# A change to a kernel

A Trainium2 kernel in raw Bass. Each change is traced through the code before it is run; then its result is given, and at the end why.

## The inputs

From the reference program:

~~~python
kernel_name = 'mk_conv_preact_d4_conv_nhwc768_r4_536b5c'
~~~

The reference program's inputs, by name, type and shape:

~~~text
x: float32 [1, 16, 16, 192]
L0_conv_qkv_w: float32 [192, 576]
L0_conv_qkv_b: float32 [576]
L0_conv_proj_w: float32 [192, 192]
L0_conv_proj_b: float32 [192]
L0_conv_rel_pos_h: float32 [31, 16]
L0_conv_rel_pos_w: float32 [31, 16]
L1_conv_wq: float32 [192, 192]
L1_conv_bq: float32 [192]
L1_conv_wk: float32 [192, 192]
L1_conv_bk: float32 [192]
L1_conv_wv: float32 [192, 192]
L1_conv_bv: float32 [192]
L1_conv_wo: float32 [192, 192]
L1_conv_bo: float32 [192]
L1_conv_attn_biases: float32 [12, 2]
L1_conv_ln1_g: float32 [192]
L1_conv_ln1_b: float32 [192]
L1_conv_ln3_g: float32 [192]
L1_conv_ln3_b: float32 [192]
L1_conv_w1: float32 [192, 768]
L1_conv_b1: float32 [768]
L1_conv_w2: float32 [768, 192]
L1_conv_b2: float32 [192]
L2_conv_registers: float32 [16, 192]
L2_conv_qkv_w: float32 [576, 192]
L2_conv_qkv_b: float32 [576]
L2_conv_out_w: float32 [192, 192]
L2_conv_out_b: float32 [192]
L3_conv_qkv_w: float32 [576, 192]
L3_conv_qkv_b: float32 [576]
L3_conv_proj_w: float32 [192, 192]
L3_conv_proj_b: float32 [192]
L3_conv_rel_pos_h: float32 [63, 16]
L3_conv_rel_pos_w: float32 [63, 16]
~~~

## The kernel

This version passes the check below. Parts that the changes do not touch are left out, as marked.

~~~python
from contextlib import ExitStack
import numpy as np
import concourse.bass as bass
from concourse import mybir
from concourse.alu_op_type import AluOpType as ALU
ACT = mybir.ActivationFunctionType
AX = mybir.AxisListType
F32 = mybir.dt.float32
F32R = mybir.dt.float32r
BF16 = mybir.dt.bfloat16
SIDE = 16
T = SIDE * SIDE
C = 192
CC = 96
NC = C // CC
HD = 16
NH = C // HD
HPC = CC // HD
P = 128
NG = 3
GH = 4
NPR = 6
DMA_WARM = (16, 0, 0, 20)
EARLY = 2
AFTER_MAXIMA = (8, 9)
MOVED_AFTER = {0: (2,), 3: (4, 6), 6: (8,), 7: (10,)}
NREG = 16
FF = 768
FM = FF // P
KEY0 = NREG
REG1 = KEY0 + T
KW = REG1 + 32
REACH = (SIDE // 2 + 3) * SIDE
WINDOW = NREG + REACH
GN_GROUP = C // 32
GN_EPS = 1e-5
LN_EPS = 1e-5
NREL = 2 * SIDE - 1
QK_SCALE = HD ** -0.5
MASKED = -2.0 ** 100
LAYERS = 4
REL_LAYERS = (0, 3)
TURNED = HD // 2 * HPC
KEYS_AT = 64
PACKED = KEYS_AT + TURNED
Q2 = NG * P
BLOCKS = 7
FREE = P - BLOCKS * HD
Q_HIGH, Q_LOW, Q_AGAIN, ROW_HIGH, COL_HIGH, ROW_LOW, COL_LOW = range(BLOCKS)
VEC = {name: 2 * n for n, name in enumerate(
    [f"bk{l}" for l in range(LAYERS)] + ["bkp"]
    + [f"{v}{l}" for l in range(LAYERS) for v in ("bq", "bo")] + ["bqp", "ln1g", "ln1b", "ln3g", "ln3b", "b2"])}
SCALED = ("w0", "w2", "w1", "wp", "w3")
def build(nc, a, out):
    with ExitStack() as ctx:
        def sb(name, shape, dt=F32):
            return ctx.enter_context(nc.sbuf_tensor(name, shape, dt))
        def key_column(l):
            return Q2 if l in REL_LAYERS else C
        def rows_of(stack, block, first=0, last=T):
            return stack[FREE + block:P:BLOCKS, :, first:last]
        def ps(name, shape):
            return ctx.enter_context(nc.psum_tensor(name, shape, F32))
        X = sb("X", [CC, NC, T])
        XN = sb("XN", [CC, NC, T])
        FL = sb("FL", [CC, NC, T])
        DV = sb("DV", [CC, NC, T])
        SQ = sb("SQ", [CC, NC, T])
        EPS = sb("EPS", [P, 1])
        ONES = sb("ONES", [1, P])
        VE = sb("VE", [CC, T])
        Y0 = sb("Y0", [CC, T])
        YN = sb("YN", [CC, T])
        QF = sb("QF", [CC, NC, T])
        KF = sb("KF", [CC, NC, T])
        QH = sb("QH", [CC, NC, T], F32R)
        QL = sb("QL", [CC, NC, T], F32R)
        KH = sb("KH", [CC, NC, T], F32R)
        KL = sb("KL", [CC, NC, T], F32R)
        QHL = sb("QHL", [P, NG, T], F32R)
        RF = {part: sb(f"RF{part}", [TURNED, NC, T]) for part in "qk"}
        RH = sb("RH", [P, NG, T], F32R)
        RL = sb("RL", [P, NG, T], F32R)
        QS = [sb(f"QS{i}", [P, NH, T], F32R) for i in range(2)]
        KS = sb("KS", [P, NH, KW], F32R)
        VX = sb("VX", [P, 2, NH, 32])
        VR = sb("VR", [P, NH, 32])
        PR = sb("PR", [P, NPR, 2 * T])
        PG = [sb(f"PG{i}", [P, T]) for i in range(2)]
        NM = [sb(f"NM{i}", [P, 2, P], F32R) for i in range(2)]
        TURNED_U = sb("TURNED_U", [P, T // 32, 32])
        TURNED_O = sb("TURNED_O", [P, T // 32, 32])
        RD = sb("RD", [P, T // 32, 1])
        O = [sb(f"O{i}", [P, T]) for i in range(NG)]
        SUMS = sb("SUMS", [CC, NC, 2])
        SQUARED = sb("SQUARED", [CC, NC, T])
        GM = sb("GM", [CC, NC, 2])
        GT = sb("GT", [CC, 6, NC])
        WQKV = [sb(f"WQKV{l}", [CC, NC, key_column(l) + 2 * C]) for l in range(LAYERS)]
        WP = sb("WP", [CC, NC, NC * PACKED])
        WO = [sb(f"WO{l}", [P, NG, C]) for l in range(LAYERS)]
        VB = sb("VB", [P, LAYERS, C])
# ... lines 103 to 105 left out
        VECS = sb("VECS", [PACKED, 2 * len(VEC)])
        QBIAS = sb("QBIAS", [P, len(REL_LAYERS), NG])
        RELT = sb("RELT", [P, 4, GH * 32])
        RELH = sb("RELH", [P, 4, GH * 32], F32R)
        RELL = sb("RELL", [P, 4, GH * 32], F32R)
        ROPE = sb("ROPE", [PACKED, 2, T])
        GAVG = sb("GAVG", [CC, CC])
        ONESC = sb("ONESC", [CC, CC])
        HOT = sb("HOT", [P, T])
        PCOL = sb("PCOL", [P, 3])
        ABT = sb("ABT", [P, 2, NH])
        ABH = sb("ABH", [P, 2, NH], F32R)
        ABL = sb("ABL", [P, 2, NH])
        ABS = sb("ABS", [P, 3, NH])
        REGT = sb("REGT", [CC, NC, P])
        KRF = sb("KRF", [CC, NC, NREG])
        KRH = sb("KRH", [CC, NC, NREG], F32R)
        KRL = sb("KRL", [CC, NC, NREG], F32R)
        VRB = sb("VRB", [P, C])
        WARM = sb("WARM", [P, 512], BF16)
        IDF = sb("IDF", [P, P])
        IDR = sb("IDR", [P, P], F32R)
        RINGS = [[ps(f"RING{r}{i}", [P, 512]) for i in range(2)] for r in range(2)]
        PA = ps("PA", [P, 512])
        PB = ps("PB", [P, 512])
        PC = [ps(f"PC{i}", [P, 512]) for i in range(2)]
        def hidden(m):
            return PR[:, m // 2, m % 2 * T:(m % 2 + 1) * T]
        RING_OF = {"q": 1, "w": 1, "vr": 1, "r": 1, "e": 1, "f": 1}
        MAXIMA = [PB, RINGS[0][1], RINGS[0][0]]
        def ring_order(l):
            found = [("q", l, 0), ("w", l, 0)] if l in REL_LAYERS else []
            found += [("vr", 0, 0)] if l == 0 else []
            for h in range(NH):
                if l == 2 and h in (EARLY, GH, NH - 2):
                    found.append(("r", l, h // GH))
                if h not in AFTER_MAXIMA:
                    found.append(("e", l, h))
            if l == 1:
                found += [("f", l, m) for m in range(FM // 2)]
            return found
        def readers(kind, l, i):
            return {"e": [("probs", i + 1)], "r": [("reg probs", i + 1)],
                    "f": [("hid", 2 * i + 2)], "q": [("ql", NG)], "w": [("rel l", 4)], "vr": [("vr", 1)]}[kind]
# ... lines 150 to 154 left out
        def rel_bank(l, w, b):
            if w == 0:
                return PC[b]
            return slot("w", l, 0) if b else PA
        def rel_psum(l, w, b):
            terms = rel_bank(l, w, b)[0:64, 0:NG * P]
            if w == 0:
                return terms.rearrange("p (r g c) -> p g r c", r=SIDE // 2, g=NG)
            return terms.rearrange("p (c g r) -> p g r c", c=SIDE // 2, g=NG)
        def q_psum(l, g):
            return PA[:, g * T:(g + 1) * T] if g < 2 else slot("q", l, 0)[:, 0:T]
        def chunk_psum(part, l, i):
            bank = PA if part == "q" else PB
            if l not in REL_LAYERS:
                return (PC[part == "k"] if i else bank)[0:CC, 0:T]
            return bank[0:CC, i * T:(i + 1) * T]
        def swapped_rows(part):
            return slice(KEYS_AT, PACKED) if part == "k" else slice(0, TURNED)
        def swapped_psum(i):
            return (PC[0] if i else PA)[0:PACKED, T:2 * T]
        def rel_part(tile, w, b):
            if w == 0:
                return tile[0:64, :, :].rearrange("p g (b r c) -> p b g r c", b=2, r=SIDE // 2)[:, b]
            return tile[64:128, :, :].rearrange("p g (r b c) -> p b g r c", r=SIDE, b=2)[:, b]
        def reach(l, k):
            if l != 2:
                return slice(0, T)
            return slice(T - REACH, T) if k else slice(0, REACH)
        def half(tile, l, k):
            n = REACH if l == 2 else T
            return tile[:, k * n:(k + 1) * n]
        def exponents(l, h):
            return RINGS[0][h % 2] if h in AFTER_MAXIMA else slot("e", l, h)
        def slot(*use):
            return RINGS[RING_OF[use[0]]][number[use] % 2]
        loads = [("x", X, "xT"), ("gavg", GAVG, "gavg"), ("vecs", VECS, "vecs"), ("w0", WQKV[0], "w0"),
                 ("qbias", QBIAS, "qbias"), ("relt", RELT, "relt"), ("vb", VB, "vb"), ("w2", WQKV[2], "w2"), ("regt", REGT, "regt")]
        loads += [("pcol", PCOL, "pcol"), ("wo0", WO[0], "wo0"),
                 ("hot", HOT, "hot"), ("abt", ABT, "abt")]
        later_loads = [
                 ("w1", WQKV[1], "w1"), ("wp", WP, "wp"),
                 ("rope", ROPE, "rope"), ("wo1", WO[1], "wo1"), ("ff1", W1, "ff1"), ("ff2", W2, "ff2"),
                 ("b1", B1, "b1"), ("wo2", WO[2], "wo2"), ("w3", WQKV[3], "w3"), ("wo3", WO[3], "wo3")]
        names = [f"{name} loaded" for name, _, _ in loads + later_loads]
        names += ["ident", "backgrounds", "warm", "keys zero", "act chain", "dve chain", "pool chain", "hot rows",
                  "zero rows", "kr psum", "kr f", "kr parts", "kr stack", "vr psum", "vr", "ab cols",
                  "ab rows", "mask rows", "k scaled", "rel hi", "rel lo", "idr", "rows clear", "stored", "hid psum", "hid", "ff psum"]
        signals = {name: {l: count for l in range(LAYERS)} for name, count in {
            "squares": NC, "gstats": 1, "ve": 1, "gm": 1, "y0": 1, "xn": 2,
            "v psum": 1, "k stack": 3 * 16, "max psum": NH, "max": NH, "v": 2, "early psum": 1, "early": 1, "mt psum": NG, "mt": NH // 2 - 1,
            "scores": NH, "probs": NH, "pv": NH, "o": NG, "y psum": 1}.items()}
        signals |= {name: {l: NC for l in range(LAYERS)} for name in ("kh", "kl")}
        signals |= {"q psum": {0: NG, 1: NC, 2: NC, 3: NG}, "k psum": {0: 1, 1: NC, 2: NC, 3: 1},
                    "turned": {1: 4 * NC}, "qf": {1: NC}, "kf": {1: NC},
                    "qh": {0: NG, 1: NC, 2: NC, 3: NG}, "ql": {0: NG, 1: NC, 2: NC, 3: NG},
                    "q stack": {l: 3 * 16 for l in range(LAYERS)}, "later heads": {l: 6 * 16 for l in (1, 2)}}
        signals |= {"x": {l: 3 * NC if l == 1 else NC for l in range(LAYERS)}, "sums": {0: 1}}
        signals |= {name: {l: count for l in REL_LAYERS} for name, count in {
            "rel psum": 4, "rel h": 4, "rel l": 4,
            "rel stack": 4 * 16}.items()}
        signals |= {name: {t: count for t in (1, 3)} for name, count in {
            "ln mean": 1, "dev": 2, "sq": 2, "ln var psum": 1, "ln ve": 1, "ln ln": 1, "ln y0": 1, "ln t": 2, "ni": 2}.items()}
        signals |= {name: {2: NG} for name in ("reg psum", "reg probs")}
        signals |= {name: {1: 0} for name in ("kr f", "vr", "hid")}
        names += [name for name in signals if name not in names]
        sems = {name: ctx.enter_context(nc.semaphore(name.replace(" ", "_"))) for name in names}
        def sem(name):
            return sems[name]
        def upto(name, l, count):
            return sems[name], sum(c for k, c in signals[name].items() if k < l) + count
        def loaded(eng, *what):
            for name in what:
                eng.wait_ge(sem(f"{name} loaded"), 16)
        def vec(name, i, rows=slice(0, CC)):
            return VECS[rows, VEC[name] + i:VEC[name] + i + 1]
        block = ctx.enter_context(nc.Block())
        @block.sync
        def _(sync):
            def load(wanted):
                for name, tile, src in wanted:
                    dst = tile[:, :, :] if len(tile.shape) == 3 else tile[:, :]
                    sync.dma_start(dst, a[src]).then_inc(sem(f"{name} loaded"), 16)
            load(loads)
            for l in range(LAYERS):
                def move(signal, stack, src, done, count=None):
                    sync.wait_ge(*upto(signal, l, count or signals[signal][l]))
                    sync.dma_start(stack.bitcast(F32), src.bitcast(F32)).then_inc(sem(done), 16)
                queries = QS[l % 2]
                if l == 1:
# ... lines 244 to 274 left out
        def _(pool):
            g = nc.gpsimd
            g.memset(WARM[:, :], 0.0).then_inc(sem("warm"), 1)
            pool.wait_ge(sem("warm"), 1)
            g.memset(IDF[:, :], 0.0).then_inc(sem("pool chain"), 1)
            pool.wait_ge(sem("pool chain"), 1)
            g.affine_select(out=IDF[:, :], in_=IDF[:, :], compare_op=ALU.not_equal, fill=1.0, base=0,
                            pattern=[[-1, P]], channel_multiplier=1).then_inc(sem("ident"), 1)
            pool.wait_ge(sem("ident"), 1)
# ... lines 284 to 286 left out
            for block in (ROW_HIGH, COL_HIGH, ROW_LOW, COL_LOW):
                pool.dma_start(rows_of(KS, block, KEY0, REG1),
                               a["hot"][FREE + block:P:BLOCKS, None, :].to_broadcast([HD, NH, T])).then_inc(sem("hot rows"), 16)
            pool.dma_start(KS[0:FREE, :, KEY0:REG1 + NREG], a["ones"]).then_inc(sem("zero rows"), 16)
            pool.dma_start(QS[0][0:FREE, :, :], a["zeros"]).then_inc(sem("zero rows"), 16)
            loaded(pool, "vecs")
            key_biases = VECS[:, 0:2 * (LAYERS + 1)]
            g.tensor_scalar(key_biases, key_biases, QK_SCALE, None, ALU.mult).then_inc(sem("k scaled"), 1)
            pool.wait_ge(sem("k scaled"), 1)
            def scale_keys(name, w, first=C):
                loaded(pool, name)
                g.tensor_scalar(w[:, :, first:first + C], w[:, :, first:first + C], QK_SCALE, None, ALU.mult)\
                    .then_inc(sem("k scaled"), 1)
                pool.wait_ge(sem("k scaled"), 2 + SCALED.index(name))
            scale_keys("w0", WQKV[0], Q2)
            for n, (tile, value) in enumerate((
                    (ONES[:, :], 1.0), (VX[:, :, :, :], 1.0), (NM[0][:, :, :].bitcast(F32), 0.0),
                    (NM[1][:, :, :].bitcast(F32), 0.0), (ONESC[:, :], 1.0 / C), (EPS[:, :], LN_EPS), (VR[:, :, :], 0.0))):
                g.memset(tile, value).then_inc(sem("backgrounds"), 1)
                pool.wait_ge(sem("backgrounds"), n + 1)
            scale_keys("w2", WQKV[2])
            for l in range(LAYERS):
# ... lines 309 to 311 left out
                if l == 0:
                    pool.wait_ge(sem("ab cols"), 1)
                    loaded(pool, "hot")
                    for h in range(NH):
                        g.tensor_scalar(QS[1][:, h, :], HOT[:, :], ABS[:, 2, h:h + 1], ABS[:, 1, h:h + 1], ALU.mult, ALU.add).then_inc(sem("ab rows"), 1)
                        pool.wait_ge(sem("ab rows"), h + 1)
                    scale_keys("w1", WQKV[1])
                    loaded(pool, "wp")
                    for m in range(NC):
                        keys = WP[:, :, m * PACKED + KEYS_AT:(m + 1) * PACKED]
                        ins = g.tensor_scalar(keys, keys, QK_SCALE, None, ALU.mult)
                        if m < NC - 1:
                            ins.then_inc(sem("pool chain"), 1)
# ... lines 325 to 328 left out
                if l == 1:
# ... lines 330 to 336 left out
                    for block in (ROW_HIGH, COL_HIGH, ROW_LOW, COL_LOW):
                        pool.dma_start(rows_of(QS[0], block), a["mask"][FREE + block:P:BLOCKS, None, :].to_broadcast([HD, NH, T]))\
                            .then_inc(sem("mask rows"), 16)
                    pool.wait_ge(sem("turned"), 6)
                    g.tensor_tensor(QF[0:TURNED, 1, :], QF[0:TURNED, 1, :], RF["q"][:, 1, :], ALU.add).then_inc(sem("qf"), 1)
                    pool.wait_ge(*upto("qh", 1, 2))
                    g.tensor_tensor(QL[:, 1, :], QF[:, 1, :], QH[:, 1, :].bitcast(F32), ALU.subtract).then_inc(sem("ql"), 1)
        @block.scalar
        def _(act):
            n = [0]
            def link(ins):
                n[0] += 1
                ins.then_inc(sem("act chain"), 1)
                act.wait_ge(sem("act chain"), n[0])
            A = nc.scalar.activation
            def rel_parts():
                loaded(act, "relt")
                A(RELH[:, :, :], RELT[:, :, :], ACT.Copy).then_inc(sem("rel hi"), 1)
            def squares(l):
                if l == 0:
                    loaded(act, "x")
                for i in range(NC):
                    if l:
                        act.wait_ge(*upto("x", l - 1, signals["x"][l - 1] - NC + i + 1))
                    A(SQUARED[:, i, :], X[:, i, :], ACT.Square, accum_out=SUMS[:, i, 1:2]).then_inc(sem("squares"), 1)
            def rsqrt_gn(l):
                act.wait_ge(*upto("ve", l, 1))
                link(A(GT[:, 1, :], GT[:, 0, :], ACT.Ln))
                A(GT[:, 2, :], GT[:, 1, :], ACT.Exp, scale=-0.5).then_inc(sem("y0"), 1)
            def layer_norm(t):
                for i in range(NC):
                    act.wait_ge(*upto("dev", t, i + 1))
                    A(SQ[:, i, :], DV[:, i, :], ACT.Square).then_inc(sem("sq"), 1)
                act.wait_ge(*upto("ln var psum", t, 1))
                A(Y0[:, :], PB[0:CC, 0:T], ACT.Ln, bias=EPS[0:CC, :]).then_inc(sem("ln ln"), 1)
                act.wait_ge(*upto("ln ln", t, 1))
                A(Y0[:, :], Y0[:, :], ACT.Exp, scale=-0.5).then_inc(sem("ln y0"), 1)
                g, b = ("ln1g", "ln1b") if t == 1 else ("ln3g", "ln3b")
                for i in range(NC):
                    act.wait_ge(*upto("ln t", t, i + 1))
                    A(XN[:, i, :], SQ[:, i, :], ACT.Identity, bias=vec(b, i), scale=vec(g, i))\
                        .then_inc(sem("ni"), 1)
            def k_high(l, i):
                act.wait_ge(*upto("k psum", l, i + 1 if l == 2 else 1))
                A(KH[:, i, :], chunk_psum("k", l, i), ACT.Identity, bias=vec(f"bk{l}", i)).then_inc(sem("kh"), 1)
            def move_keys(l):
                act.wait_ge(*upto("kh", l, 1))
                for block in (Q_HIGH, Q_LOW):
                    act.dma_start(rows_of(KS, block, KEY0, REG1)[:, 0:HPC].bitcast(F32), KH[:, 0, :].bitcast(F32))\
                        .then_inc(sem("k stack"), 16)
            def queries_keys(l):
                if l == 1:
                    for i in range(NC):
                        act.wait_ge(*upto("qf", 1, i + 1))
                        A(QH[:, i, :], QF[:, i, :], ACT.Copy).then_inc(sem("qh"), 1)
                        act.wait_ge(*upto("kf", 1, i + 1))
                        A(KH[:, i, :], KF[:, i, :], ACT.Copy).then_inc(sem("kh"), 1)
                        if i == 0:
                            move_keys(l)
                if l == 2:
                    for i in range(NC):
                        act.wait_ge(*upto("q psum", l, i + 1))
                        A(QH[:, i, :], chunk_psum("q", l, i), ACT.Identity, bias=vec("bq2", i))\
                            .then_inc(sem("qh"), 1)
                        k_high(l, i)
                        if i == 0:
                            move_keys(l)
                if l in REL_LAYERS:
                    if l == 0:
                        loaded(act, "qbias")
                    for g in range(NG):
                        act.wait_ge(*upto("q psum", l, max(g + 1, 2)))
                        A(QHL[:, g, :], q_psum(l, g), ACT.Identity, bias=QBIAS[:, REL_LAYERS.index(l), g:g + 1])\
                            .then_inc(sem("qh"), 1)
                if l in REL_LAYERS:
# ... lines 412 to 417 left out
            def value_columns(l):
                act.wait_ge(*upto("v psum", l, 1))
                if l == 0:
                    act.wait_ge(sem("backgrounds"), 2)
                for c in range(2):
                    A(VX[:, c, :, 0:HD], RINGS[0][0][:, c * C:(c + 1) * C].rearrange("p (h d) -> p h d", h=NH),
                      ACT.Copy).then_inc(sem("v"), 1)
            def early_maxima(l):
                act.wait_ge(*upto("early psum", l, 1))
                A(QS[l % 2][0:GH, 0:2, :], PA[0:GH, None, 0:T].to_broadcast([GH, 2, T]), ACT.Copy).then_inc(sem("early"), 1)
            def maxima(l, first):
                act.wait_ge(*upto("mt psum", l, first // GH + 1))
                A(QS[l % 2][0:GH, first:first + 2, :], PA[0:GH, None, 0:T].to_broadcast([GH, 2, T]), ACT.Copy)\
                    .then_inc(sem("mt"), 1)
            def probs(l, h):
                act.wait_ge(*upto("scores", l, h + 1))
                if h >= NPR:
                    act.wait_ge(*upto("pv", l, h - NPR + 1))
                n = 2 * (REACH if l == 2 else T)
                A(PR[:, h % NPR, 0:n], exponents(l, h)[:, 0:n], ACT.Exp).then_inc(sem("probs"), 1)
            def reg_probs(l, g):
                act.wait_ge(*upto("reg psum", l, g + 1))
                if g >= 2:
                    act.wait_ge(*upto("pv", l, GH * (g - 1)))
                A(PG[g % 2][:, :], slot("r", l, g)[:, 0:T], ACT.Exp).then_inc(sem("reg probs"), 1)
            act.preload_act_table_set("natural_log_exp_and_others")
            for l in range(LAYERS):
# ... lines 445 to 453 left out
                if l == 0:
                    act.wait_ge(sem("kr psum"), 1)
                    for i in range(NC):
                        A(KRF[:, i, :], RINGS[0][1][0:CC, i * NREG:(i + 1) * NREG], ACT.Identity,
                          bias=vec("bk2", i)).then_inc(sem("kr f"), 1)
                early_maxima(l)
                for h in range(NH):
# ... lines 461 to 465 left out
                if l == 1:
# ... lines 467 to 469 left out
                    for m in range(FM):
                        act.wait_ge(sem("hid psum"), m // 2 + 1)
                        A(hidden(m), slot("f", 1, m // 2)[:, m % 2 * T:(m % 2 + 1) * T], ACT.Gelu, bias=B1[:, m:m + 1])\
                            .then_inc(sem("hid"), 1)
                    act.preload_act_table_set("natural_log_exp_and_others")
        @block.vector
        def _(dve):
            n = [0]
            def link(ins):
                n[0] += 1
                ins.then_inc(sem("dve chain"), 1)
                dve.wait_ge(sem("dve chain"), n[0])
            V = nc.vector
            def selectors():
                dve.wait_ge(sem("ident"), 1)
                V.tensor_copy(IDR[:, :], IDF[:, :]).then_inc(sem("idr"), 1)
            def rel_parts():
                dve.wait_ge(sem("rel hi"), 1)
                V.tensor_tensor(RELL[:, :, :], RELT[:, :, :], RELH[:, :, :].bitcast(F32), ALU.subtract)\
                    .then_inc(sem("rel lo"), 1)
            def bias_cols():
                loaded(dve, "abt", "pcol")
                r = slice(0, P)
                link(V.tensor_copy(ABH[r], ABT[r]))
                link(V.tensor_tensor(ABL[r], ABT[r], ABH[r].bitcast(F32), ALU.subtract))
                link(V.tensor_scalar(ABS[r, 0:2], ABH[r].bitcast(F32), PCOL[r, 0:1], None, ALU.mult))
                link(V.scalar_tensor_tensor(out=ABS[r, 0:2], in0=ABL[r], scalar=PCOL[r, 1:2], in1=ABS[r, 0:2],
                                            op0=ALU.mult, op1=ALU.add))
                V.tensor_tensor(ABS[r, 2], ABS[r, 0], ABS[r, 1], ALU.subtract).then_inc(sem("ab cols"), 1)
            def group_norm(l, dst):
                if l == 0:
                    V.tensor_reduce(SUMS[:, :, 0], X[:, :, :], AX.X, ALU.add).then_inc(sem("sums"), 1)
                dve.wait_ge(*upto("gstats", l, 1))
                group = PA[0:CC, 0:2 * NC].rearrange("p (i s) -> p i s", i=NC)
                for i in range(NC):
                    n[0] += 1
                    V.tensor_scalar(GT[:, 3, i:i + 1], group[:, i, 0:1], group[:, i, 0:1], None, ALU.mult)\
                        .then_inc(sem("dve chain"), 1)
                dve.wait_ge(sem("dve chain"), n[0])
                V.scalar_tensor_tensor(out=GT[:, 0, :], in0=group[:, :, 1], scalar=GN_EPS, in1=GT[:, 3, :],
                                       op0=ALU.add, op1=ALU.subtract).then_inc(sem("ve"), 1)
                V.tensor_copy(GM[:, :, :], group).then_inc(sem("gm"), 1)
                dve.wait_ge(*upto("y0", l, 1))
                link(V.tensor_tensor(GT[:, 3, :], GT[:, 2, :], GT[:, 2, :], ALU.mult))
                link(V.scalar_tensor_tensor(out=GT[:, 4, :], in0=GT[:, 3, :], scalar=-0.5, in1=GT[:, 0, :],
                                            op0=ALU.mult, op1=ALU.mult))
                link(V.scalar_tensor_tensor(out=GT[:, 5, :], in0=GT[:, 4, :], scalar=1.5, in1=GT[:, 2, :],
                                            op0=ALU.add, op1=ALU.mult))
                dve.wait_ge(*upto("gm", l, 1))
                for i in range(NC):
                    V.tensor_scalar(dst[:, i, :], X[:, i, :], GM[:, i, 0:1], GT[:, 5, i:i + 1],
                                    ALU.subtract, ALU.mult).then_inc(sem("xn"), 1)
            def layer_norm(t):
                dve.wait_ge(*upto("ln mean", t, 1))
                for i in range(NC):
                    V.tensor_tensor(DV[:, i, :], FL[:, i, :], PA[0:CC, 0:T], ALU.subtract)\
                        .then_inc(sem("dev"), 1)
                dve.wait_ge(*upto("ln ln", t, 1))
                V.tensor_scalar(VE[:, :], PB[0:CC, 0:T], LN_EPS, None, ALU.add).then_inc(sem("ln ve"), 1)
                dve.wait_ge(*upto("ln ve", t, 1))
                dve.wait_ge(*upto("ln y0", t, 1))
                link(V.tensor_tensor(YN[:, :], Y0[:, :], Y0[:, :], ALU.mult))
                link(V.scalar_tensor_tensor(out=YN[:, :], in0=YN[:, :], scalar=-0.5, in1=VE[:, :],
                                            op0=ALU.mult, op1=ALU.mult))
                link(V.scalar_tensor_tensor(out=YN[:, :], in0=YN[:, :], scalar=1.5, in1=Y0[:, :],
                                            op0=ALU.add, op1=ALU.mult))
                for i in range(NC):
                    V.tensor_tensor(SQ[:, i, :], DV[:, i, :], YN[:, :], ALU.mult).then_inc(sem("ln t"), 1)
            def hi_lo(src, hi, lo, src_ready, hi_signal, hi_ready, lo_signal):
                dve.wait_ge(*src_ready)
                V.tensor_copy(hi, src).then_inc(sem(hi_signal), 1)
                dve.wait_ge(*hi_ready)
                V.tensor_tensor(lo, src, hi.bitcast(F32), ALU.subtract).then_inc(sem(lo_signal), 1)
            def rotated(part, i, dst, done):
                dve.wait_ge(*upto(f"{part} psum", 1, i + 1))
                V.scalar_tensor_tensor(out=dst[:, i, :], in0=chunk_psum(part, 1, i), scalar=vec(f"b{part}1", i),
                                       in1=ROPE[0:CC, 0, :], op0=ALU.add, op1=ALU.mult).then_inc(sem("turned"), 1)
                rows = swapped_rows(part)
                V.scalar_tensor_tensor(out=RF[part][:, i, :], in0=swapped_psum(i)[rows], scalar=vec(f"b{part}p", i, rows),
                                       in1=ROPE[rows, 1, :], op0=ALU.add, op1=ALU.mult).then_inc(sem("turned"), 1)
                if part == "k" or i == 0:
                    dve.wait_ge(sem("turned"), 4 * i + (4 if part == "k" else 2))
                    V.tensor_tensor(dst[0:TURNED, i, :], dst[0:TURNED, i, :], RF[part][:, i, :], ALU.add).then_inc(sem(done), 1)
            def rotated_low(part, i, src, hi, lo):
                dve.wait_ge(*upto(f"{part}h", 1, i + 1))
                V.tensor_tensor(lo[:, i, :], src[:, i, :], hi[:, i, :].bitcast(F32), ALU.subtract)\
                    .then_inc(sem(f"{part}l"), 1)
            def queries_keys(l):
                def low_part(lo, part, hi, bias, ready, done, i):
                    dve.wait_ge(*upto(ready, l, i + 1 if l == 2 else NC))
                    V.scalar_tensor_tensor(out=lo[:, i, :], in0=chunk_psum(part, l, i),
                                           scalar=vec(bias, i), in1=hi[:, i, :].bitcast(F32), op0=ALU.add,
                                           op1=ALU.subtract).then_inc(sem(done), 1)
                if l == 1:
                    loaded(dve, "rope")
# ... lines 565 to 571 left out
                else:
# ... lines 573 to 576 left out
                    else:
                        for g in range(NG):
                            dve.wait_ge(*upto("qh", l, max(g + 1, 2)))
                            V.scalar_tensor_tensor(out=QHL[64:128, g, :], in0=q_psum(l, g)[64:128],
                                                   scalar=QBIAS[64:128, REL_LAYERS.index(l), g:g + 1],
                                                   in1=QHL[64:128, g, :].bitcast(F32), op0=ALU.add, op1=ALU.subtract)\
                                .then_inc(sem("ql"), 1)
                        for i in range(NC):
# ... lines 585 to 591 left out
            def maximum(l, h):
                g = h // GH
                if h == GH:
                    dve.wait_ge(*upto("early psum", l, 1))
                if h == 2 * GH:
                    dve.wait_ge(*upto("mt psum", l, 1))
                dve.wait_ge(*upto("max psum", l, h + 1))
                n_keys = WINDOW if l == 2 else T
                V.tensor_reduce(NM[1 if h < EARLY else g % 2][:, :, h % GH],
                                MAXIMA[h % 3][:, 0:2 * n_keys].rearrange("p (q k) -> p q k", q=2),
                                AX.X, ALU.max, negate=True).then_inc(sem("max"), 1)
            def normalised(l, g):
                dve.wait_ge(*upto("pv", l, GH * (g + 1)))
                link(V.transpose(TURNED_U[:, :, :].rearrange("p b r -> p (b r)"), PC[g % 2][:, 0:T]))
                link(V.reciprocal(RD[:, :, :], TURNED_U[:, :, HD:HD + 1]))
                link(V.tensor_tensor(TURNED_O[:, :, :], TURNED_U[:, :, :], RD[:, :, :].to_broadcast([P, T // 32, 32]),
                                     ALU.mult))
                V.transpose(O[g][:, :], TURNED_O[:, :, :].rearrange("p b r -> p (b r)")).then_inc(sem("o"), 1)
            def registers():
# ... lines 611 to 613 left out
                loaded(dve, "vb")
                V.tensor_tensor(VRB[:, :], slot("vr", 0, 0)[:, 0:C], VB[:, 2, :], ALU.add).then_inc(sem("vr"), 1)
                dve.wait_ge(sem("vr"), 1)
                dve.wait_ge(sem("backgrounds"), 7)
                loaded(dve, "pcol")
                for j in range(GH):
                    q = slice(32 * j, 32 * j + 32)
                    V.tensor_scalar(VR[q, j:NH:GH, 0:HD],
                                    VRB[q, :].rearrange("p (h d) -> p h d", h=NH)[:, j:NH:GH], PCOL[q, 2:3], None,
                                    ALU.mult).then_inc(sem("vr"), 1)
                    V.tensor_copy(VR[q, j:NH:GH, HD:32], PCOL[q, 2:3, None].to_broadcast([32, NG, HD]))\
                        .then_inc(sem("vr"), 1)
            selectors()
            loaded(dve, "x")
            for l in range(LAYERS):
# ... lines 629 to 643 left out
                if l != 1:
                    for i in range(NC):
                        V.scalar_tensor_tensor(out=X[:, i, :], in0=PB[0:CC, i * T:(i + 1) * T],
                                               scalar=vec(f"bo{l}", i), in1=X[:, i, :], op0=ALU.add, op1=ALU.add,
                                               accum_out=SUMS[:, i, 0:1]).then_inc(sem("x"), 1)
                else:
                    for i in range(NC):
                        V.scalar_tensor_tensor(out=FL[:, i, :], in0=PB[0:CC, i * T:(i + 1) * T],
                                               scalar=vec("bo1", i), in1=FL[:, i, :],
                                               op0=ALU.add, op1=ALU.add).then_inc(sem("x"), 1)
                    dve.wait_ge(*upto("x", 1, NC))
                    layer_norm(3)
                    for i in range(NC):
                        V.tensor_tensor(X[:, i, :], X[:, i, :], FL[:, i, :], ALU.add).then_inc(sem("x"), 1)
                    dve.wait_ge(sem("ff psum"), 1)
                    for i in range(NC):
                        dve.wait_ge(*upto("x", 1, NC + i + 1))
                        V.scalar_tensor_tensor(out=X[:, i, :], in0=PA[0:CC, i * T:(i + 1) * T],
                                               scalar=vec("b2", i), in1=X[:, i, :], op0=ALU.add, op1=ALU.add,
                                               accum_out=SUMS[:, i, 0:1]).then_inc(sem("x"), 1)
        @block.tensor
        def _(pe):
            M = nc.tensor.matmul
            def keep_warm(bank, n):
                for _ in range(n):
                    M(bank, WARM[:, 0:P], WARM[:, :], start=True, stop=True)
            def take(*use):
                if number[use] >= 2:
                    former = uses[RING_OF[use[0]]][number[use] - 2]
                    for name, count in readers(*former):
                        pe.wait_ge(*upto(name, former[1], count))
                return slot(*use)
            def chunk_ready(ready, n_ready, k):
                pe.wait_ge(ready, n_ready - NC + k + 1)
            def project(dst, w, c0, ready, n_ready):
                for k in range(NC):
                    chunk_ready(ready, n_ready, k)
                    ins = M(dst, w[:, k, c0:c0 + CC], XN[:, k, :], start=(k == 0), stop=(k == NC - 1))
                return ins
# ... lines 683 to 697 left out
            def for_maxima(l, h):
# ... lines 699 to 707 left out
                for q in range(2):
# ... lines 709 to 713 left out
                    ins = M(s[:, q * n_keys:(q + 1) * n_keys], QS[l % 2][:, h, q * P:(q + 1) * P], KS[:, h, keys],
                            start=True, stop=True)
                ins.then_inc(sem("max psum"), 1)
            def turn_early(l):
                pe.wait_ge(*upto("max", l, EARLY))
                pe.wait_ge(sem("idr"), 1)
                for q in range(2):
                    ins = M(PA[:, q * P:(q + 1) * P], NM[1][:, q, :], IDR[:, :], start=True, stop=True)
                ins.then_inc(sem("early psum"), 1)
            def turn_maxima(l, g):
                pe.wait_ge(*upto("max", l, GH * (g + 1)))
                pe.wait_ge(*(upto("mt", l, 2 * g - 1) if g else upto("early", l, 1)))
                for q in range(2):
                    ins = M(PA[:, q * P:(q + 1) * P], NM[g % 2][:, q, :], IDR[:, :], start=True, stop=True)
                ins.then_inc(sem("mt psum"), 1)
            def reg_scores(l, g):
                s = take("r", l, g)
                pe.wait_ge(*upto("mt", l, 2 * g + 1))
                for j in range(GH):
                    dst = s[32 * j:32 * j + 32, 0:T]
                    ins = M(dst, KS[:, GH * g + j, REG1:KW].bitcast(F32), QS[l % 2][:, GH * g + j, :].bitcast(F32),
                            start=True, stop=True)
                ins.then_inc(sem("reg psum"), 1)
            def scores(l, h):
# ... lines 738 to 746 left out
                for k in range(2):
                    ins = M(half(s, l, k), KS[:, h, KEY0 + k * P:KEY0 + (k + 1) * P], QS[l % 2][:, h, reach(l, k)],
                            start=True, stop=True)
                ins.then_inc(sem("scores"), 1)
            def values(l, first):
# ... lines 752 to 762 left out
                def columns(h):
                    return PC[g % 2][32 * (h % GH):32 * (h % GH) + 32, 0:T]
                if l == 2:
                    for h in heads:
                        M(columns(h), VR[:, h, :], PG[g % 2][:, :], start=True, stop=False, skip_group_check=True)
                for k in range(2):
                    for h in heads:
# ... lines 770 to 773 left out
            def out_project(l, g):
                if g == 0:
                    loaded(pe, f"wo{l}")
                pe.wait_ge(*upto("o", l, g + 1))
                for m in range(NC):
                    ins = M(PB[0:CC, m * T:(m + 1) * T], WO[l][:, g, m * CC:(m + 1) * CC], O[g][:, :],
                            start=(g == 0 and m == 0), stop=(g == NG - 1), skip_group_check=True)
                if g == NG - 1:
                    ins.then_inc(sem("y psum"), 1)
            def registers():
                s = RINGS[0][1]
                loaded(pe, "w2", "regt")
                pe.wait_ge(sem("k scaled"), 2 + SCALED.index("w2"))
                for m in range(NC):
                    for k in range(NC):
                        ins = M(s[0:CC, m * NREG:(m + 1) * NREG], WQKV[2][:, k, C + m * CC:C + (m + 1) * CC],
                                REGT[:, k, 0:NREG], start=(k == 0), stop=(k == NC - 1))
                ins.then_inc(sem("kr psum"), 1)
                s = take("vr", 0, 0)
                for k in range(NC):
                    ins = M(s[:, 0:C], REGT[:, k, :], WQKV[2][:, k, 2 * C:3 * C], start=(k == 0),
                            stop=(k == NC - 1))
                ins.then_inc(sem("vr psum"), 1)
            def layer_norm(t, free, ready, n_ready):
                pe.wait_ge(ready, n_ready)
                for k in range(NC):
                    ins = M(PA[0:CC, 0:T], ONESC[:, :], FL[:, k, :], start=(k == 0), stop=(k == NC - 1))
                ins.then_inc(sem("ln mean"), 1)
                keep_warm(free, 4)
                for k in range(NC):
                    pe.wait_ge(*upto("sq", t, k + 1))
                    ins = M(PB[0:CC, 0:T], ONESC[:, :], SQ[:, k, :], start=(k == 0), stop=(k == NC - 1))
                ins.then_inc(sem("ln var psum"), 1)
                keep_warm(free, 16)
            pe.wait_ge(sem("warm"), 1)
            for l in range(LAYERS):
                free = RINGS[0][0][:, :]
                if l:
                    pe.wait_ge(*upto("probs", l - 1, max(AFTER_MAXIMA) + 1))
                keep_warm(free, 9 if l == 0 else 10)
                if l == 0:
                    loaded(pe, "gavg")
                if l == 0:
                    pe.wait_ge(sem("sums"), 1)
                else:
                    pe.wait_ge(*upto("x", l - 1, signals["x"][l - 1]))
                pe.wait_ge(*upto("squares", l, NC))
                M(PA[0:CC, 0:2 * NC], GAVG[:, :], SUMS[:, :, :], start=True, stop=True)\
                    .then_inc(sem("gstats"), 1)
                keep_warm(free, 7)
                ready = upto("xn", l, NC)
                if l == 1:
                    pe.wait_ge(sem("backgrounds"), 7)
                    layer_norm(1, free, *ready)
                    ready = upto("ni", 1, NC)
                loaded(pe, f"w{l}")
                if l in REL_LAYERS:
                    for g in range(NG):
                        dst = q_psum(l, g) if g < 2 else take("q", l, 0)[:, 0:T]
                        for k in range(NC):
                            chunk_ready(*ready, k)
# ... lines 835 to 858 left out
                for c in range(2):
                    for k in range(NC):
                        M(s[:, c * C:(c + 1) * C], XN[:, k, c * P:(c + 1) * P],
                          WQKV[l][:, k, key_column(l) + C:key_column(l) + 2 * C], start=(k == 0), stop=False)
                    ins = M(s[:, c * C:(c + 1) * C], ONES[:, :], VB[0:1, l, :], start=False, stop=True)
                ins.then_inc(sem("v psum"), 1)
                if l in REL_LAYERS:
                    keep_warm(RINGS[0][1][:, :], 2)
                    relative(l)
                if l == 0:
# ... lines 869 to 879 left out
                pe.wait_ge(*upto("kl", l, NC if l in REL_LAYERS else 1))
                keep_warm(PB[:, :], DMA_WARM[l])
                pe.wait_ge(*upto("q stack", l, signals["q stack"][l]))
                pe.wait_ge(*upto("k stack", l, 48))
# ... lines 884 to 886 left out
                for h in range(3):
                    for_maxima(l, h)
                keep_warm(spare, 2)
                for_maxima(l, 3)
                keep_warm(spare, 1)
                turn_early(l)
                for_maxima(l, 4)
                keep_warm(spare, 2)
                scores(l, 0)
                for_maxima(l, 5)
                scores(l, 1)
                turn_maxima(l, 0)
                for_maxima(l, 6)
                keep_warm(PC[1][:, :], 1)
                if l == 2:
                    reg_scores(l, 0)
# ... lines 903 to 932 left out
                if l == 1:
                    free = take("f", 1, 0)[:, :]
                    keep_warm(free, 4)
                    layer_norm(3, free, *upto("x", 1, NC))
                    loaded(pe, "ff1", "ff2")
                    pe.wait_ge(*upto("ni", 3, NC))
                    for m in range(FM // 2):
                        s = take("f", 1, m)
# ... lines 941 to 946 left out
                    for c in range(FM):
                        pe.wait_ge(sem("hid"), c + 1)
                        for m in range(NC):
                            ins = M(PA[0:CC, m * T:(m + 1) * T], W2[:, c, m * CC:(m + 1) * CC], hidden(c),
                                    start=(c == 0 and m == 0), stop=(c == FM - 1), skip_group_check=True)
                    ins.then_inc(sem("ff psum"), 1)
def layouts(inp):
# ... lines 954 to 960 left out
    def qk_order(l, w):
        by_head = (order_rel, order_turned, order, order_rel)[l]
        q = w[..., np.tile(order2, (1, 2)).reshape(Q2)] if l in REL_LAYERS else w[..., by_head]
        k = w[..., C + by_head]
        return np.concatenate([q, k, w[..., 2 * C:]], -1)
    def chunks(w):
        return np.ascontiguousarray(w.reshape(NC, CC, -1).transpose(1, 0, 2))
    def column(v):
        return v.reshape(NC, CC).T
    def by_quadrant(w):
        padded = np.zeros((NG, GH, 32, C), f32)
        padded[:, :, :HD] = w.reshape(NG, GH, HD, C)
        return np.ascontiguousarray(padded.transpose(1, 2, 0, 3).reshape(P, NG, C))
    def swapped(w):
        return w.reshape(*w.shape[:-1], NH, 2, HD // 2)[..., ::-1, :].reshape(w.shape)
    def toeplitz(rel):
        t = np.zeros((2, HD, GH, 32, GH), f32)
        for j in range(GH):
            t[:, :, j, :NREL, j] = rel[:NREL][::-1].T
        return t.reshape(P, GH * 32)
    L = {k: np.asarray(v) for k, v in inp.items()}
# ... lines 982 to 989 left out
    def packed(q, k):
        both = np.zeros((*q.shape[:-1], NC, PACKED), f32)
        for w, first in ((q, 0), (k, KEYS_AT)):
            turned = swapped(w)[..., order_turned].reshape(*w.shape[:-1], NC, CC)[..., :TURNED]
            both[..., first:first + TURNED] = turned
        return both
# ... lines 996 to 1002 left out
    named |= {"ln1g": L["L1_conv_ln1_g"],
              "ln1b": L["L1_conv_ln1_b"], "ln3g": L["L1_conv_ln3_g"], "ln3b": L["L1_conv_ln3_b"],
              "b2": L["L1_conv_b2"]}
    for name, v in named.items():
        vecs[:CC, VEC[name]:VEC[name] + NC] = column(v)
    place = np.arange(T)
    row, col, k = place // SIDE, place % SIDE, np.arange(SIDE)[:, None]
    hot = np.zeros((P, T), f32)
    block = [slice(FREE + b, P, BLOCKS) for b in range(BLOCKS)]
# ... lines 1012 to 1049 left out
def kernel(**inputs):
    import concourse.bacc as bacc
    from concourse.bass_utils import run_bass_kernel_spmd
    nc = bacc.Bacc("TRN2", target_bir_lowering=False, num_devices=1)
    arrays = layouts(inputs)
    args = {name: nc.dram_tensor(f"in_{name}", v.shape, F32, kind="ExternalInput").ap() for name, v in arrays.items()}
    out = nc.dram_tensor("out_xT", (CC, NC, T), F32, kind="ExternalOutput").ap()
    build(nc, args, out)
    r = run_bass_kernel_spmd(nc, [{f"in_{name}": v for name, v in arrays.items()}], core_ids=[0])
    got = r.results[0]["out_xT"]
    return got.transpose(2, 1, 0).reshape(1, SIDE, SIDE, C)
~~~

## The check

Each version is built for the chip and then run in the instruction-level simulator with its race detector on. The run must end, and the outputs must be finite and agree with the reference within bounds. A version can fail by a data race, a semaphore race, a deadlock, NaN or inf, wrong values, a read of memory that it has not written, or a refusal by the build. The simulator fills memory that was never written with NaN and refuses most reads of bytes that still belong to an earlier tile.

## Change 1, to the kernel above

~~~diff
--- before.py
+++ after.py
@@ -68,9 +68,9 @@
         SQ = sb("SQ", [CC, NC, T])
         EPS = sb("EPS", [P, 1])
         ONES = sb("ONES", [1, P])
-        VE = sb("VE", [CC, T])
-        Y0 = sb("Y0", [CC, T])
-        YN = sb("YN", [CC, T])
+        VE = sb("VE", [P, 2])
+        Y0 = sb("Y0", [P, 2])
+        YN = sb("YN", [P, 2])
         QF = sb("QF", [CC, NC, T])
         KF = sb("KF", [CC, NC, T])
         QH = sb("QH", [CC, NC, T], F32R)
@@ -213,7 +213,7 @@
             "rel psum": 4, "rel h": 4, "rel l": 4,
             "rel stack": 4 * 16}.items()}
         signals |= {name: {t: count for t in (1, 3)} for name, count in {
-            "ln mean": 1, "dev": 2, "sq": 2, "ln var psum": 1, "ln ve": 1, "ln ln": 1, "ln y0": 1, "ln t": 2, "ni": 2}.items()}
+            "ln mean": 1, "dev": 2, "sq": 2, "ln var psum": 1, "ln ve": 1, "ln ln": 1, "ln y0": 1, "ln yn": 1, "ln spread": 1, "ln t": 2, "ni": 2}.items()}
         signals |= {name: {2: NG} for name in ("reg psum", "reg probs")}
         signals |= {name: {1: 0} for name in ("kr f", "vr", "hid")}
         names += [name for name in signals if name not in names]
@@ -368,7 +368,7 @@
                     act.wait_ge(*upto("dev", t, i + 1))
                     A(SQ[:, i, :], DV[:, i, :], ACT.Square).then_inc(sem("sq"), 1)
                 act.wait_ge(*upto("ln var psum", t, 1))
-                A(Y0[:, :], PB[0:CC, 0:T], ACT.Ln, bias=EPS[0:CC, :]).then_inc(sem("ln ln"), 1)
+                A(Y0[:, :], PB[:, 0:2], ACT.Ln, bias=EPS[:, :]).then_inc(sem("ln ln"), 1)
                 act.wait_ge(*upto("ln ln", t, 1))
                 A(Y0[:, :], Y0[:, :], ACT.Exp, scale=-0.5).then_inc(sem("ln y0"), 1)
                 g, b = ("ln1g", "ln1b") if t == 1 else ("ln3g", "ln3b")
@@ -525,16 +525,17 @@
                     V.tensor_tensor(DV[:, i, :], FL[:, i, :], PA[0:CC, 0:T], ALU.subtract)\
                         .then_inc(sem("dev"), 1)
                 dve.wait_ge(*upto("ln ln", t, 1))
-                V.tensor_scalar(VE[:, :], PB[0:CC, 0:T], LN_EPS, None, ALU.add).then_inc(sem("ln ve"), 1)
+                V.tensor_scalar(VE[:, :], PB[:, 0:2], LN_EPS, None, ALU.add).then_inc(sem("ln ve"), 1)
                 dve.wait_ge(*upto("ln ve", t, 1))
                 dve.wait_ge(*upto("ln y0", t, 1))
                 link(V.tensor_tensor(YN[:, :], Y0[:, :], Y0[:, :], ALU.mult))
                 link(V.scalar_tensor_tensor(out=YN[:, :], in0=YN[:, :], scalar=-0.5, in1=VE[:, :],
                                             op0=ALU.mult, op1=ALU.mult))
-                link(V.scalar_tensor_tensor(out=YN[:, :], in0=YN[:, :], scalar=1.5, in1=Y0[:, :],
-                                            op0=ALU.add, op1=ALU.mult))
+                V.scalar_tensor_tensor(out=YN[:, :], in0=YN[:, :], scalar=1.5, in1=Y0[:, :],
+                                       op0=ALU.add, op1=ALU.mult).then_inc(sem("ln yn"), 1)
+                dve.wait_ge(*upto("ln spread", t, 1))
                 for i in range(NC):
-                    V.tensor_tensor(SQ[:, i, :], DV[:, i, :], YN[:, :], ALU.mult).then_inc(sem("ln t"), 1)
+                    V.tensor_tensor(SQ[:, i, :], DV[:, i, :], PA[0:CC, 0:T], ALU.mult).then_inc(sem("ln t"), 1)
             def hi_lo(src, hi, lo, src_ready, hi_signal, hi_ready, lo_signal):
                 dve.wait_ge(*src_ready)
                 V.tensor_copy(hi, src).then_inc(sem(hi_signal), 1)
@@ -800,11 +801,17 @@
                     ins = M(PA[0:CC, 0:T], ONESC[:, :], FL[:, k, :], start=(k == 0), stop=(k == NC - 1))
                 ins.then_inc(sem("ln mean"), 1)
                 keep_warm(free, 4)
-                for k in range(NC):
-                    pe.wait_ge(*upto("sq", t, k + 1))
-                    ins = M(PB[0:CC, 0:T], ONESC[:, :], SQ[:, k, :], start=(k == 0), stop=(k == NC - 1))
+                for q in range(2):
+                    for k in range(NC):
+                        pe.wait_ge(*upto("sq", t, k + 1))
+                        ins = M(PB[:, q:q + 1], SQ[:, k, q * P:(q + 1) * P], ONESC[:, 0:1], start=(k == 0), stop=(k == NC - 1))
                 ins.then_inc(sem("ln var psum"), 1)
-                keep_warm(free, 16)
+                keep_warm(free, 5)
+                pe.wait_ge(*upto("ln yn", t, 1))
+                for q in range(2):
+                    ins = M(PA[0:CC, q * P:(q + 1) * P], YN[:, q:q + 1].to_broadcast([P, CC]), IDF[:, :], start=True, stop=True)
+                ins.then_inc(sem("ln spread"), 1)
+                keep_warm(free, 4)
             pe.wait_ge(sem("warm"), 1)
             for l in range(LAYERS):
                 free = RINGS[0][0][:, :]
~~~

### Trace

**Step 1. The diff, hunk by hunk.**
- Allocation: VE, Y0 and YN go from `[CC, T]` to `[P, 2]` in SBUF.
- Signals: "ln yn" and "ln spread" are added, one count each for t = 1 and t = 3.
- Scalar `layer_norm`: Ln now reads `PB[:, 0:2]` with `EPS[:, :]` and writes Y0 [128, 2].
- Vector `layer_norm`: VE reads `PB[:, 0:2]`. The last YN step increments "ln yn" instead of the chain, then "ln spread" is awaited. The two "ln t" products read `PA[0:CC, 0:T]` in place of YN.
- Tensor `layer_norm`: the variance goes to PB columns 0 and 1 with SQ stationary and a column of ONESC moving. After "ln yn", two matmuls spread YN into `PA[0:CC, 0:256]` and increment "ln spread". The warm counts change from 16 to 5 and 4.

**Step 2. Shapes and arithmetic of the variance.** For q = 0, k = 0, the stationary operand is `SQ[:, 0, 0:128]`, 96 by 128, and the moving operand is `ONESC[:, 0:1]`, 96 by 1, valued 1/192. The output is 128 by 1 at `PB[:, 0:1]`. Over k = 0, 1 this sums all 192 channels per position. For q = 1 the positions are 128 to 255 and the column is 1. Does the `start=True` of q = 1 damage column 0? It clears bits over the bank, not data, as the Trainium skill's PSUM page states, and the q = 0 group has already had its last matmul. Column 0 stays intact.

**Step 3. Variance waits.** At t = 1, `upto("sq", 1, 1)` is 1 and `upto("sq", 1, 2)` is 2; for q = 1 both are already met. At t = 3 they are 3 and 4. "ln var psum" rides on the last of four matmuls, and TensorE's matmuls complete in order, so Ln sees both columns. The bias EPS is [128, 1], fully memset by the pool as background 6; PE waits `sem("backgrounds"), 7` before `layer_norm(1`, and Ln follows PE's signal. All 128 rows are defined.

**Step 4. Newton step on [128, 2].** Ln increments "ln ln". DVE then reads PB, so the two readers of that bank do not coincide. VE is awaited by "ln ve", and Y0 by "ln y0". The first two YN steps are linked; the third reads YN after `dve.wait_ge(sem("dve chain"), n[0])`. Removing the third link leaves n[0] two higher instead of three, matched by two increments, so later chain values agree. PE waits `upto("ln yn", t, 1)`, which is 1 at t = 1 and 2 at t = 3.

**Step 5. The spread matmul.** The stationary operand is `YN[:, q:q+1].to_broadcast([P, CC])`, 128 by 96; the moving operand is `IDF[:, :]`, 128 by 128, both F32. Output [m, n] is the sum over p of YN[p, q] times I[p, n], which is YN[n, q] on every row m. Columns q·128 + n hold the right position. IDF is written under "ident"; DVE waits that before "idr", and PE waits `sem("idr"), 1` in `turn_early(0)`, before layer 1. The zero step in the stationary free dimension keeps the partition in dim 0; the Trainium skill does not say that such a step is barred.

**Step 6. Does the spread overwrite PA while "dev" still reads it?** ACT's square i waits `upto("dev", t, i + 1)`, and PE waits both "sq" counts before the spread. Both "dev" reads have completed by then. The SQ rewrite is equally covered: "ln t" follows Ln, which follows the variance matmuls that read SQ.

**Step 7. Is there a cycle?** PE waits "ln yn", which needs Ln, Exp and DVE; these need "ln var psum", issued before. DVE waits "ln spread", which needs only "ln yn". ACT's Identity waits "ln t". The chain is linear, so nothing hangs here.

**Step 8. Who overwrites PA after the spread at t = 1?** DVE reads PA twice now: product i = 0 raises "ln t" to 1, product i = 1 raises it to 2. ACT's Identity i = 0 waits `upto("ln t", t, i + 1)`, value 1, and raises "ni" to 1. On PE, `ready = upto("ni", 1, NC)` gives 2, and `chunk_ready` waits `n_ready - NC + k + 1`: for k = 0 that is 2 − 2 + 0 + 1 = 1, for k = 1 it is 2.

So the first matmul of a projection at layer 1 may issue once "ni" is 1, meaning only product 0 is known complete. Product 1 need not have read PA. Before the change it read YN from SBUF, and PA was free from the "dev" reads on.

**Step 9. Does that first matmul write PA?** For layer 1, `chunk_psum("q", 1, 0)` is `PA[0:CC, 0:T]`, the very bytes product 1 reads. `swapped_psum(0)` is `PA[0:PACKED, T:2 * T]`, the same bank. The key chunk 0 is PB. The order of these projections lies in left-out lines 835 to 858. The printed evidence is DVE's `rotated`: for i = 0 queries wait "turned" at 2 and keys at 4, so queries are consumed first, and `rotated` reads the swapped bank after only its part's signal. A query or swapped projection first means PA is written under "ni" ≥ 1. Were a key projection first, its k = 1 wait on 2 would close the gap before PA is touched.

Does anything else order product 1 before that write? The waits of `project` are only `chunk_ready`; `loaded(pe, f"w{l}")` concerns DMA. The intervening `keep_warm(free, 4)` is queue work on PE and orders nothing on DVE. DVE queue order does not help either, since ACT is released by product 0's own increment.

**Step 10. The t = 3 use.** There PE waits `upto("ni", 3, NC)` in full before the hidden matmuls, and PA is next written after "hid". Both products have then finished. YN and Y0 reuse at t = 3 follows PE's t = 1 spread through "ln spread". This use closes.

**Step 11. Weighing.** Values, shapes, counts and new waits hold up. The one fault is the early release in step 8: DVE's second product reads PA while PE's first layer 1 projection may write the same bank with only "ni" = 1 behind it. It depends on the unseen projection order, which the printed consumer order suggests starts with PA. The forecast is a data race in PSUM, with a pass left if a key projection or another wait comes first.

Verdict before the run: it fails with a data race (chance of passing: 30 in 100).

### Result

The version failed with a data race.

~~~text
PsumBankConflict: PSUM bank conflict (core 0): PE WRITE(PA) and the earlier DVE READ(PA) both use PSUM bank 4, partitions 0-31, and nothing orders them: the earlier instruction is DVE instruction #80 and engine PE is only synchronized with DVE instructions through #79.
Prior Instruction I-746 : DVE TensorTensor out=[dt.float32@SQ_set+256:[[512, 96], [1, 256]]] in=[dt.float32@DV_set+256:[[512, 96], [1, 256]], dt.float32@PA_set:[[512, 96], [1, 256]]] op=AluOpType.mult  update:S[ln_t]++1
Current Instruction I-1368 :  PE Matmult wait:S[ni]>=1 out=[dt.float32@PA_set:[[512, 96], [1, 256]]] in=[dt.float32@XN_set:[[512, 96], [1, 256]], dt.float32@WQKV1_set:[[1152, 96], [1, 96]]] start_tensor_calc=True stop_tensor_calc=False tile_size=(128, 128) tile_position=(0, 0) 
~~~

## Trying a fix

Step 8 found this fault. PE's layer 1 write to PA starts at `S[ni]>=1`, which vouches for DVE only through #79, the i = 0 product. DVE #80 (I-746), the i = 1 product at `DV_set+256`, still reads PA. PE must wait for both "ln t" increments.

~~~diff
--- before.py
+++ after.py
@@ -833,4 +833,5 @@
                     pe.wait_ge(sem("backgrounds"), 7)
                     layer_norm(1, free, *ready)
+                    pe.wait_ge(*upto("ln t", 1, NC))
                     ready = upto("ni", 1, NC)
                 loaded(pe, f"w{l}")
~~~

`upto("ln t", 1, NC)` is 2, the completion of both products, so every later PE write to PA follows them. They need only "ln spread", issued earlier on PE, so no cycle arises. The t = 3 products already precede PE's next PA write through the full "ni" wait and "hid". The remaining risk is a value or bank fault in code that the first run never reached. Chance of passing: 90 in 100.

The patched version passed the check.

The run confirms that the wait for both "ln t" increments closes the reported conflict and that nothing behind it fails; the patched version was not run on a chip. It cures the fault and keeps the whole change. It gives up only the overlap of PE's first k = 0 matmul with the second product, which is the race itself; that matmul may still overlap ACT's second Identity. A wait for "ni" at 2 would also cover both products, since the second Identity waits for both "ln t" increments. The end of PE's `layer_norm` would also do, at the price of a redundant wait at t = 3.

## Why change 1 failed

The rule is that accesses of two engines to one PSUM bank and quadrant must be ordered by semaphores, directly or through a chain. For this write the order must cover the last earlier read of the bank. It comes from the message and the Trainium skill's PSUM page.

The same per-chunk release stands in the passing kernel. There the products read YN in SBUF, and PA's last DVE readers were the "dev" subtractions, covered by "sq".

A chip can be harmed: an overlap raises `PSUM_COLLISION`, and the second product may read wrong data. Whether the two overlap in time there is not shown.

The trace in hindsight. The forecast was right, and by the real cause. Step 8 decided it, with the wait of 1 for k = 0, and step 9 named `PA[0:CC, 0:T]` as the victim and rightly found that neither `loaded` nor `keep_warm` orders DVE. Both hold.

Step 9 inferred the projection order, since lines 835 to 858 are left out. The message settles that doubt: the matmul that waits for "ni" ≥ 1 writes PA's first 256 columns, so a query projection comes first. The chance of 30 in 100 was room left for that unseen order.

The patched version's pass supports the shapes and the broadcast operand of steps 2 to 5, and the closing of the t = 3 use in step 10, in the simulator only.

To carry over. When a change moves an operand from SBUF into a PSUM bank, find the next accesses of other engines to that bank and quadrant and check that each is ordered after the last new read, by its own wait or an earlier one; a per-chunk wait may release it after the first.
